# A change to a kernel

A Trainium2 kernel in raw Bass. Each change is traced through the code before it is run; then its result is given, and at the end why.

## The inputs

From the reference program:

~~~python
kernel_name = 'mk_decoder_postln_d1_seqx_r2_c5ebb8'
~~~

The reference program's inputs, by name, type and shape:

~~~text
x: float32 [16, 512, 512]
ctx_1024: float32 [16, 77, 512]
mask_BxSxS2_bk0: bool [16, 512, 77]
L0_attn_W_q: float32 [512, 512]
L0_attn_W_k: float32 [512, 512]
L0_attn_W_v: float32 [512, 512]
L0_attn_W_o: float32 [512, 512]
L0_attn_beta_param: float32 [16]
L0_xattn_Wq: float32 [512, 512]
L0_xattn_bq: float32 [512]
L0_xattn_Wk: float32 [512, 512]
L0_xattn_bk: float32 [512]
L0_xattn_Wv: float32 [512, 512]
L0_xattn_bv: float32 [512]
L0_xattn_Wo: float32 [512, 512]
L0_xattn_bo: float32 [512]
L0_ffn_w_gate: float32 [1536, 512]
L0_ffn_w_up: float32 [1536, 512]
L0_ffn_w_down: float32 [512, 1536]
~~~

## The kernel

This version passes the check below. Parts that the changes do not touch are left out, as marked.

~~~python
from contextlib import ExitStack
import concourse.bass as bass
from concourse import mybir
F32 = mybir.dt.float32
F32R = mybir.dt.float32r
BF16 = mybir.dt.bfloat16
I16 = mybir.dt.int16
U16 = mybir.dt.uint16
U8 = mybir.dt.uint8
I32 = mybir.dt.int32
ALU = mybir.AluOpType
ACT = mybir.ActivationFunctionType
AX = mybir.AxisListType.X
RMAX = bass.bass_isa.ReduceOp.max
P = 128
D = 512
HID = 1536
TB = 512
# ... lines 19 to 24 left out
CTX = 77
# ... lines 26 to 38 left out
def split_weights_stage(nc, jobs, tag, prefetch):
    with ExitStack() as ctx:
        def sem(name):
            return nc.alloc_semaphore(f"{tag}_{name}")
        raw = ctx.enter_context(nc.sbuf_tensor(f"{tag}_raw", [P, 2, D // P, D], F32))
        loaded = [sem("loaded0"), sem("loaded1")]
        hi_done, lo_done = sem("hi_done"), sem("lo_done")
# ... lines 46 to 64 left out
def self_phase(nc, ident, identb, x, x_t, x1, w, beta, NB):
    K = D // P
# ... lines 67 to 72 left out
    with ExitStack() as ctx:
        def sb(name, shape, dt=F32):
            return ctx.enter_context(nc.sbuf_tensor("a_" + name, shape, dt))
        def ps(name, shape):
            return ctx.enter_context(nc.psum_tensor("a_" + name, shape, F32))
        def sem(name):
            return nc.alloc_semaphore("a_" + name)
        wq, wk, wv, wo = ((sb(f"w{n}_hi", [P, K, D], F32R), sb(f"w{n}_lo", [P, K, D], F32R)) for n in "qkvo")
        x_in = sb("x_in", [P, K, TB])
        x_loaded = sem("x_loaded")
# ... lines 83 to 118 left out
        stored = [sem(f"stored{u}") for u in range(2)]
        N = 4 * NB
# ... lines 121 to 154 left out
        def _(sp):
            sp.dma_start(beta_b[:, :], beta).then_inc(s["beta_loaded"], 16)
            def load_x(c):
                sp.wait_ge(s["x_lo_done"], c * 4)
                fetch_x(sp, c)
# ... lines 160 to 181 left out
        def _(pe):
# ... lines 183 to 193 left out
            def project(c, u, i, bank):
# ... lines 195 to 198 left out
                xt_hi, xt_lo = xt[u]
# ... lines 200 to 458 left out
        def _(dve):
# ... lines 460 to 489 left out
            def peaks(n):
                dve.wait_ge(s["scored"], n + 1)
                nc.vector.tensor_reduce(top[:, :, 0:K], score[:, :, 0:K * S].rearrange("p h (f e) -> p h f e", e=S), AX, ALU.max).then_inc(s["topped"], 1)
# ... lines 493 to 508 left out
            def spread(n):
                dve.wait_ge(s["top_turned"], n + 1)
                wait(dve, s["flipped"], n)
                nc.vector.tensor_tensor(top_t[:, :, :], score[:, 0, K * S:K * S + P].unsqueeze(1).broadcast_to([P, K, P]),
                                        minus[:, :].unsqueeze(2).broadcast_to([P, K, P]), ALU.mult).then_inc(s["top_moved"], 1)
# ... lines 514 to 580 left out
def cross_phase(nc, ident, identb, x1, x2, ctx_t, mask, w, bq, bk, bv, bo, x_top, NB):
    K = D // P
    XH = 8
    HD = D // XH
    C = CTX
    CP = C + 1
    SCALE = HD ** -0.5
    with ExitStack() as ctx:
        def sb(name, shape, dt=F32):
            return ctx.enter_context(nc.sbuf_tensor("x_" + name, shape, dt))
        def ps(name, shape):
            return ctx.enter_context(nc.psum_tensor("x_" + name, shape, F32))
        def sem(name):
            return nc.alloc_semaphore("x_" + name)
# ... lines 595 to 598 left out
        x_loaded, c_loaded, m_loaded = sem("x_loaded"), sem("c_loaded"), sem("m_loaded")
# ... lines 600 to 611 left out
        xt_hi, xt_lo = sb("xt_hi", [P, K, TB], F32R), sb("xt_lo", [P, K, TB], F32R)
# ... lines 613 to 625 left out
        total, rec = sb("total", [P, 2, XH]), sb("rec", [P, 2, XH])
# ... lines 627 to 641 left out
        stored = [sem(f"stored{u}") for u in range(2)]
        N = 4 * NB
        block = ctx.enter_context(nc.Block())
        @block.sync
        def _(sp):
# ... lines 647 to 650 left out
            def load_x(b):
                wait(sp, s["x_turned"], b * 4)
                fetch_x(sp, b)
# ... lines 654 to 902 left out
                    nc.vector.tensor_reduce(top[:, r, g::2], score[:, g, 0:4 * C].rearrange("p (f c) -> p f c", f=4), AX, ALU.max).then_inc(s["topped"], 1)
# ... lines 904 to 979 left out
def gate_stage(nc, ident, x_top, x2, gate, xt_kept, w_gate, w_up, wg_hi, wg_lo, wu_hi, wu_lo, xt_hi, xt_lo, xs, gate_top, gate_max, NBLK):
    K = D // P
    J = HID // P
    NG = J // 4
    G = D // QBLOCK
    with ExitStack() as ctx:
        def sb(name, shape, dt=F32):
            return ctx.enter_context(nc.sbuf_tensor("ga_" + name, shape, dt))
        def sem(name):
            return nc.alloc_semaphore("ga_" + name)
        x_in = sb("x_in", [P, 4, D])
        x_int = sb("x_int", [P, 4, D], I16)
        xt_int = sb("xt_int", [P, 2, K, TB], I16)
        stage = sb("stage", [P, NG, 4, TB])
        part, total = sb("part", [P, 1]), sb("total", [P, 1])
        w_in, w_int, w_deq = sb("w_in", [P, 2, D]), sb("w_int", [P, 2, D], I16), sb("w_deq", [P, 2, D])
        w_top, w_scale, w_inv = sb("w_top", [P, 2, G]), sb("w_scale", [P, 2, G]), sb("w_inv", [P, 2, G])
        acc = ctx.enter_context(nc.psum_tensor("ga_acc", [P, 4, TB], F32))
# ... lines 998 to 1000 left out
        x_loaded, x_rounded, x_ready = sem("x_loaded"), sem("x_rounded"), sem("x_ready")
        turned, moved, hi_done, lo_done = sem("turned"), sem("moved"), sem("hi_done"), sem("lo_done")
        products, evacuated, topped = sem("products"), sem("evacuated"), sem("topped")
        stored = [sem(f"stored{s}") for s in range(NG)]
        x_stored = [sem(f"x_stored{u}") for u in range(2)]
        w_loaded = [sem(f"w_loaded{u}") for u in range(2)]
        w_topped, w_scaled, w_inverted, w_rounded = sem("w_topped"), sem("w_scaled"), sem("w_inverted"), sem("w_rounded")
# ... lines 1008 to 1012 left out
        def _(sp):
            def load_x(b):
                wait(sp, turned, b * K)
                sp.dma_start(x_in[:, :, :], x2[b]).then_inc(x_loaded, 16)
            def load_w(w):
                src, hi, lo, r = weight(w)
                if w >= 2:
                    sp.wait_ge(w_rounded, w - 1)
                sp.dma_start(w_in[:, w % 2, :], src[r, :, :]).then_inc(w_loaded[w % 2], 16)
# ... lines 1022 to 1085 left out
        def _(act):
# ... lines 1087 to 1098 left out
            def high_w(w):
                src, hi, lo, r = weight(w)
                act.wait_ge(w_turned, w + 1)
                nc.scalar.activation(hi[:, :, r * P:(r + 1) * P], w_psum[:, w % 2, :].rearrange("p (k m) -> p k m", k=K), ACT.Copy).then_inc(w_hi_done, 1)
# ... lines 1103 to 1108 left out
            for b in range(NBLK):
                more = b + 1 < NBLK
                for j in range(J):
# ... lines 1112 to 1117 left out
                    if b >= 1 and j % 4 == 0:
                        act.wait_ge(stored[j // 4], b * 16)
                    nc.scalar.activation(stage[:, j // 4, j % 4, :], acc[:, n % 4, :], ACT.Copy, scale=xs[:, 1:2]).then_inc(evacuated, 1)
# ... lines 1121 to 1127 left out
        def _(pool):
            pool.wait_ge(reduced, 1)
            nc.gpsimd.partition_all_reduce(total[:, :], part[:, :], P, RMAX).then_inc(everywhere, 1)
        @block.vector
        def _(dve):
# ... lines 1133 to 1135 left out
            def low(b):
                dve.wait_ge(hi_done, b + 1)
                nc.vector.tensor_tensor(xt_lo[b % 2][:, :, :], xt_int[:, b % 2, :, :], xt_hi[b % 2][:, :, :], ALU.subtract).then_inc(lo_done, 1)
            def grouped(tile):
                return tile.rearrange("p (g e) -> p g e", e=QBLOCK)
            def spread(tile, w):
                return tile[:, w % 2, :].unsqueeze(2).broadcast_to([P, G, QBLOCK])
            def quantise(w):
                dve.wait_ge(w_loaded[w % 2], 16 * (w // 2 + 1))
                nc.vector.tensor_reduce(w_top[:, w % 2, :], grouped(w_in[:, w % 2, :]), AX, ALU.max, apply_absolute_value=True).then_inc(w_topped, 1)
                dve.wait_ge(w_topped, w + 1)
                if w >= 2:
                    dve.wait_ge(w_dequant, w - 1)
                nc.vector.tensor_scalar(w_scale[:, w % 2, :], w_top[:, w % 2, :], 1.0 / WQMAX, 1e-12, ALU.mult, ALU.max).then_inc(w_scaled, 1)
                dve.wait_ge(w_scaled, w + 1)
                nc.vector.reciprocal(w_inv[:, w % 2, :], w_scale[:, w % 2, :]).then_inc(w_inverted, 1)
                dve.wait_ge(w_inverted, w + 1)
                nc.vector.tensor_tensor(grouped(w_int[:, w % 2, :]), grouped(w_in[:, w % 2, :]), spread(w_inv, w), ALU.mult).then_inc(w_rounded, 1)
                dve.wait_ge(w_rounded, w + 1)
                if w >= 2:
                    dve.wait_ge(w_turned, w - 1)
                nc.vector.tensor_tensor(grouped(w_deq[:, w % 2, :]), grouped(w_int[:, w % 2, :]), spread(w_scale, w), ALU.mult).then_inc(w_dequant, 1)
            def low_w(w):
                src, hi, lo, r = weight(w)
                dve.wait_ge(w_hi_done, w + 1)
                nc.vector.tensor_tensor(lo[:, :, r * P:(r + 1) * P], w_psum[:, w % 2, :].rearrange("p (k m) -> p k m", k=K),
                                        hi[:, :, r * P:(r + 1) * P], ALU.subtract).then_inc(w_lo_done, 1)
            nc.vector.tensor_reduce(part[:, :], x_top[:, :], AX, ALU.max).then_inc(reduced, 1)
# ... lines 1164 to 1167 left out
            nc.vector.tensor_copy(xs[:, 0:1], total[:, :]).then_inc(xs_done, 1)
            nc.vector.tensor_scalar(xs[:, 1:2], total[:, :], 1.0 / QMAX, 1e-12, ALU.mult, ALU.max).then_inc(xs_done, 1)
            dve.wait_ge(xs_done, 2)
            nc.vector.reciprocal(xs[:, 2:3], xs[:, 1:2]).then_inc(xs_done, 1)
            float_x(0)
            low(0)
            for b in range(NBLK):
                more = b + 1 < NBLK
                for j in range(J):
# ... lines 1177 to 1182 left out
                        float_x(b + 1)
                    dve.wait_ge(evacuated, n + 1)
                    nc.vector.tensor_reduce(gate_max[:, n:n + 1], stage[:, j // 4, j % 4, :], AX, ALU.max)
                    nc.vector.tensor_reduce(gate_top[:, n:n + 1], stage[:, j // 4, j % 4, :], AX, ALU.max,
                                            apply_absolute_value=True).then_inc(topped, 1)
                    if j == 5 and 1 <= b <= J:
                        quantise(J + b - 1)
                    if j == 9 and more:
# ... lines 1191 to 1216 stand in the diff
        g_rounded, sig_done, s_rounded, silu_done, h_rounded = sem("g_rounded"), sem("sig_done"), sem("s_rounded"), sem("silu_done"), sem("h_rounded")
# ... lines 1218 to 1226 stand in the diff
        all_s, all_silu, all_topped = sem("all_s"), sem("all_silu"), sem("all_topped")
        all_loaded = [sem(f"all_loaded{u}") for u in range(2)]
# ... lines 1229 to 1242 stand in the diff
                if i >= 2:
                    sp.wait_ge(g_rounded, i - 1)
                sp.dma_start(flat(g_in, i), group(gate, i)).then_inc(g_loaded[i % 2], 16)
# ... lines 1246 to 1258 stand in the diff
                    load_any(0, q)
                with sp.Fori(0, NBLK // 2 - 1) as c:
                    for q in range(2 * NG):
                        sp.wait_ge(all_rounded, c * 2 * NG + q + 1)
                        load_any(c * 2 + (q + 2) // NG, q + 2)
                for q in range(2 * NG - 2):
                    sp.wait_ge(all_rounded, N - 2 * NG + q + 1)
                    load_any(NBLK - 2 + (q + 2) // NG, q + 2)
                sp.wait_ge(all_rounded, N)
# ... lines 1268 to 1289 stand in the diff
                wait(pe, lo_done, b)
                for j in range(J):
                    n = b * J + j
                    if n >= 8:
                        pe.wait_ge(evacuated, n - 7)
                    for k in range(K):
                        for m, (w, x) in enumerate(((wu_hi, xt_hi[1 - b % 2]), (wu_hi, xt_lo[1 - b % 2]), (wu_lo, xt_hi[1 - b % 2]))):
                            mm = nc.tensor.matmul(acc[:, n % 8, :], w[:, k, j * P:(j + 1) * P], x[:, k, :],
                                                  start=(k == 0 and m == 0), stop=(k == K - 1 and m == 2))
                    mm.then_inc(products, 1)
        @block.scalar
        def _(act):
            def high(b):
# ... lines 1303 to 1309 stand in the diff
                    act.wait_ge(h_rounded, i - 1)
                    act.wait_ge(abs_done, i - 1)
                nc.scalar.activation(sig[:, i % 2, :], g_int[:, i % 2, :], ACT.Sigmoid, scale=ms[:, 1:2]).then_inc(sig_done, 1)
            def round_h(i):
# ... lines 1314 to 1326 stand in the diff
            act.wait_ge(peak_g_done, 1)
            nc.scalar.activation(peak_sig[:, :], peak_g[:, :], ACT.Sigmoid, scale=ms[:, 1:2]).then_inc(peak_sig_done, 1)
            act.wait_ge(below_done, 1)
            with act.If(act.value_load(below[0:1, 0:1], min_val=0, max_val=1) == 1):
                with act.Fori(0, NBLK // 2) as c:
                    for q in range(2 * NG):
                        act.wait_ge(all_loaded[q % 2], (c * NG + q // 2) * 16 + 16)
                        act.wait_ge(all_topped, c * 2 * NG + q + 1)
                        nc.scalar.activation(g_int[:, q % 2, :], g_in[:, q % 2, :], ACT.Copy, scale=ms[:, 0:1]).then_inc(all_rounded, 1)
                        act.wait_ge(all_rounded, c * 2 * NG + q + 1)
                        nc.scalar.activation(sig[:, q % 2, :], g_int[:, q % 2, :], ACT.Sigmoid, scale=ms[:, 1:2]).then_inc(all_sig, 1)
            for i in range(N):
                b, s = i // NG, i % NG
# ... lines 1340 to 1348 stand in the diff
                        high(b + 1)
                    if j == 2 and i >= 1:
                        round_h(i - 1)
                    if j == 3 and i >= 1:
                        absolute(i - 1)
            round_h(N - 1)
            absolute(N - 1)
        @block.gpsimd
        def _(pool):
            pool.wait_ge(reduced, 2)
            nc.gpsimd.partition_all_reduce(total[:, 0:2], part[:, 0:2], P, RMAX).then_inc(everywhere, 1)
            pool.wait_ge(reduced, 3)
            nc.gpsimd.partition_all_reduce(total[:, 2:3], part[:, 2:3], P, RMAX).then_inc(everywhere, 1)
            for i in range(N):
                pool.wait_ge(g_loaded[i % 2], i // 2 * 16 + 16)
                if i >= 2:
                    pool.wait_ge(silu_done, i - 1)
                nc.gpsimd.tensor_scalar(g_int[:, i % 2, :], g_in[:, i % 2, :], ms[:, 0:1], 1.0, ALU.mult, ALU.mult).then_inc(g_rounded, 1)
        @block.vector
# ... lines 1368 to 1374 stand in the diff
            nc.vector.tensor_scalar(ms[:, 1:2], total[:, 0:1], 1.0 / QMAX, 1e-12, ALU.mult, ALU.max).then_inc(gs_done, 1)
            dve.wait_ge(gs_done, 1)
            nc.vector.reciprocal(ms[:, 0:1], ms[:, 1:2]).then_inc(gs_done, 1)
            dve.wait_ge(peak_sig_done, 1)
            nc.vector.tensor_scalar(peak_s[:, :], peak_sig[:, :], SIG_ONE, SIG_ONE - 1.0, ALU.mult, ALU.min).then_inc(peak_s_done, 1)
            dve.wait_ge(peak_s_done, 1)
            nc.vector.scalar_tensor_tensor(peak[:, :], peak_g[:, :], ms[:, 1:2], peak_s[:, :], ALU.mult, ALU.mult).then_inc(peak_done, 1)
            dve.wait_ge(peak_done, 1)
            nc.vector.tensor_copy(silu_top[:, :], peak[:, 0:1].broadcast_to([P, silu_top.shape[1]])).then_inc(top_set, 1)
            nc.vector.tensor_scalar(below[:, :], peak[:, :], SILU_NEG * SIG_ONE, None, ALU.is_lt).then_inc(below_done, 1)
            dve.wait_ge(below_done, 1)
            dve.wait_ge(top_set, 1)
            with dve.If(dve.value_load(below[0:1, 0:1], min_val=0, max_val=1) == 1):
                dve.sem_inc(all_topped, 2)
                with dve.Fori(0, NBLK // 2) as c:
                    for q in range(2 * NG):
                        n = c * 2 * NG + q
                        dve.wait_ge(all_sig, n + 1)
                        nc.vector.tensor_scalar(s_int[:, q % 2, :], sig[:, q % 2, :], SIG_ONE, SIG_ONE - 1.0, ALU.mult, ALU.min).then_inc(all_s, 1)
                        dve.wait_ge(all_s, n + 1)
                        nc.vector.scalar_tensor_tensor(sig[:, q % 2, :], g_int[:, q % 2, :], ms[:, 1:2], s_int[:, q % 2, :], ALU.mult, ALU.mult).then_inc(all_silu, 1)
                        dve.wait_ge(all_silu, n + 1)
                        nc.vector.tensor_reduce(silu_top[:, bass.ds(n, 1)], sig[:, q % 2, :], AX, ALU.max,
                                                apply_absolute_value=True).then_inc(all_topped, 1)
                dve.wait_ge(all_topped, N + 2)
            nc.vector.tensor_reduce(part[:, 2:3], silu_top[:, :], AX, ALU.max).then_inc(reduced, 1)
            low(1)
            dve.wait_ge(everywhere, 2)
            nc.vector.tensor_scalar(ms[:, 6:7], total[:, 2:3], 1.0 / SIG_ONE / QMAX, 1e-12, ALU.mult, ALU.max).then_inc(hs_done, 1)
            dve.wait_ge(hs_done, 1)
            nc.vector.reciprocal(ms[:, 2:3], ms[:, 6:7]).then_inc(hs_done, 1)
            dve.wait_ge(hs_done, 2)
            nc.vector.tensor_scalar(ms[:, 2:3], ms[:, 2:3], ms[:, 1:2], 1.0 / SIG_ONE, ALU.mult, ALU.mult).then_inc(hs_done, 1)
            for i in range(N):
                b, s = i // NG, i % NG
# ... lines 1410 to 1425 stand in the diff
    N = NBLK * NG
# ... lines 1427 to 1452 stand in the diff
        def group(tensor, i):
            return tensor[ORDER[i // NG], :, 4 * (i % NG):4 * (i % NG) + 4, :]
        def slot(tiles, i):
            return tiles[i // NG % 2][:, 4 * (i % NG):4 * (i % NG) + 4, :]
        def wide(tile, i):
# ... lines 1458 to 1481 stand in the diff
                pe.wait_ge(w_dequant, w + 1)
                if w >= 2:
                    pe.wait_ge(w_lo_done, w - 1)
                for k in range(K):
                    last = nc.tensor.transpose(w_psum[:, w % 2, k * P:(k + 1) * P], w_deq[:, w % 2, k * P:(k + 1) * P], ident[:, :])
                last.then_inc(w_turned, 1)
        @block.scalar
        def _(act):
            def high(w):
                r, c = STEPS[w]
# ... lines 1492 to 1503 stand in the diff
        def _(pool):
            pool.wait_ge(reduced, 1)
            nc.gpsimd.partition_all_reduce(total[:, :], part[:, :], P, RMAX).then_inc(everywhere, 1)
        @block.vector
        def _(dve):
            def grouped(tile):
                return tile.rearrange("p (g e) -> p g e", e=QBLOCK)
# ... lines 1511 to 1518 stand in the diff
                nc.vector.tensor_scalar(w_scale[:, w % 2, :], w_top[:, w % 2, :], 1.0 / WQMAX, 1e-12, ALU.mult, ALU.max).then_inc(w_scaled, 1)
                dve.wait_ge(w_scaled, w + 1)
# ... lines 1521 to 1527 stand in the diff
                nc.vector.tensor_tensor(grouped(w_deq[:, w % 2, :]), grouped(w_int[:, w % 2, :]), spread(w_scale, w), ALU.mult).then_inc(w_dequant, 1)
            def low(w):
                r, c = STEPS[w]
                dve.wait_ge(w_hi_done, w + 1)
                nc.vector.tensor_tensor(wd_lo[:, c * K:(c + 1) * K, r * P:(r + 1) * P], w_psum[:, w % 2, :].rearrange("p (k m) -> p k m", k=K),
                                        wd_hi[:, c * K:(c + 1) * K, r * P:(r + 1) * P], ALU.subtract).then_inc(w_lo_done, 1)
            nc.vector.tensor_reduce(part[:, :], up_top[:, :], AX, ALU.max).then_inc(reduced, 1)
            dve.wait_ge(everywhere, 1)
            nc.vector.tensor_scalar(us[:, :], total[:, :], 1.0 / QMAX, 1e-12, ALU.mult, ALU.max).then_inc(us_done, 1)
            dve.wait_ge(us_done, 1)
            nc.vector.reciprocal(ms[:, 3:4], us[:, :]).then_inc(us_done, 1)
# ... lines 1539 to 1545 stand in the diff
                                               prod_top[:, i:i + 1]).then_inc(topped, 1)
                w = i // 3
                if i % 3 == 0 and 2 <= w < W + 2:
                    low(w - 2)
                if i % 3 == 1 and w < W:
                    peak(w)
                if i % 3 == 2 and w < W:
                    quantise(w)
def down_stage(nc, h_in, u_in, up, silu, x2, out, wd_hi, wd_lo, ms, prod_top, NBLK):
    J = HID // P
    with ExitStack() as ctx:
        def sb(name, shape, dt=F32):
            return ctx.enter_context(nc.sbuf_tensor("dn_" + name, shape, dt))
        def sem(name):
            return nc.alloc_semaphore("dn_" + name)
        u_int = sb("u_int", [P, 2, J, TB], I16)
        p_int = sb("p_int", [P, 2, J, P], I16)
        o_hi, o_lo = sb("o_hi", [P, 2, J, P], F32R), sb("o_lo", [P, 2, J, P], F32R)
        x_in = sb("x_in", [P, 2, D])
        y = sb("y", [P, 2, D])
        st, mv, var = sb("st", [P, 2, 6]), sb("mv", [P, 2, 2]), sb("var", [P, 2, 1])
        rstd, half = sb("rstd", [P, 2, 1]), sb("half", [P, 1])
        acc = ctx.enter_context(nc.psum_tensor("dn_acc", [P, 4, D], F32))
        u_loaded = [sem(f"u_loaded{u}") for u in range(2)]
        h_loaded = [sem(f"h_loaded{u}") for u in range(2)]
        part, total = sb("part", [P, 1]), sb("total", [P, 1])
        s = {n: sem(n) for n in "reduced everywhere ps_done half_set u_rounded rounded hi_done lo_done products added stats stats_seen aggr var_done powed normed".split()}
        x_loaded = [sem(f"x_loaded{u}") for u in range(2)]
        stored = [sem(f"stored{u}") for u in range(2)]
        N = 4 * NBLK
        block = ctx.enter_context(nc.Block())
        @block.sync
        def _(sp):
            def load_u(b):
                sp.wait_ge(s["u_rounded"], b - 1)
                sp.dma_start(u_in[b % 2][:, :, :], up[b]).then_inc(u_loaded[b % 2], 16)
            def load_h(b):
                sp.wait_ge(s["rounded"], 4 * (b - 1))
                sp.dma_start(h_in[b % 2][:, :, :], silu[b]).then_inc(h_loaded[b % 2], 16)
            def load_x(n):
                wait(sp, s["added"], n - 1)
                sp.dma_start(x_in[:, n % 2, :], x2[n // 4, :, n % 4, :]).then_inc(x_loaded[n % 2], 16)
            def store(n):
                sp.wait_ge(s["normed"], n + 1)
                sp.dma_start(out[n // 4, :, n % 4, :], y[:, n % 2, :]).then_inc(stored[n % 2], 16)
            for n in range(N):
                load_x(n)
                if n == 0 and NBLK > 2:
# ... lines 1594 to 1596 left out
                if n % 4 == 2 and n // 4 + 3 < NBLK:
# ... lines 1598 to 1602 left out
            for u in range(2):
                sp.wait_ge(stored[u], 8 * N)
        @block.scalar
        def _(act):
            def round_u(b):
                if b >= 2:
                    act.wait_ge(u_loaded[b % 2], b // 2 * 16)
                    act.wait_ge(s["rounded"], 4 * (b - 1))
                nc.scalar.activation(u_int[:, b % 2, :, :], u_in[b % 2][:, :, :], ACT.Copy, scale=ms[:, 3:4]).then_inc(s["u_rounded"], 1)
            round_u(0)
            for n in range(N):
                act.wait_ge(s["rounded"], n + 1)
                wait(act, s["products"], n - 1)
                nc.scalar.activation(o_hi[:, n % 2, :, :], p_int[:, n % 2, :, :], ACT.Copy).then_inc(s["hi_done"], 1)
                if n % 4 == 1 and n // 4 + 1 < NBLK:
                    round_u(n // 4 + 1)
        @block.tensor
        def _(pe):
            for n in range(N):
                pe.wait_ge(s["lo_done"], n + 1)
                wait(pe, s["added"], n - 3)
                for j in range(J):
                    for m, (o, w) in enumerate(((o_hi, wd_hi), (o_hi, wd_lo), (o_lo, wd_hi))):
                        mm = nc.tensor.matmul(acc[:, n % 4, :], o[:, n % 2, j, :], w[:, j, :],
# ... lines 1627 to 1629 left out
        def _(pool):
            nc.gpsimd.memset(half[:, :], -0.5).then_inc(s["half_set"], 1)
            pool.wait_ge(s["reduced"], 1)
            nc.gpsimd.partition_all_reduce(total[:, :], part[:, :], P, RMAX).then_inc(s["everywhere"], 1)
# ... lines 1634 to 1638 left out
        def _(dve):
            def product(n):
                b, cols = n // 4, slice(n % 4 * P, (n % 4 + 1) * P)
                if n % 4 == 0:
                    dve.wait_ge(s["u_rounded"], b + 1)
                    if b >= 2:
                        dve.wait_ge(h_loaded[b % 2], b // 2 * 16)
                wait(dve, s["hi_done"], n - 1)
                wait(dve, s["lo_done"], n - 1)
                nc.vector.scalar_tensor_tensor(p_int[:, n % 2, :, :], h_in[b % 2][:, :, cols], ms[:, 4:5], u_int[:, b % 2, :, cols],
                                               ALU.mult, ALU.mult).then_inc(s["rounded"], 1)
            def low(n):
                dve.wait_ge(s["hi_done"], n + 1)
                nc.vector.tensor_tensor(o_lo[:, n % 2, :, :], p_int[:, n % 2, :, :], o_hi[:, n % 2, :, :], ALU.subtract).then_inc(s["lo_done"], 1)
            def add(n):
                r = n % 2
                dve.wait_ge(s["products"], n + 1)
                dve.wait_ge(x_loaded[r], n // 2 * 16 + 16)
                wait(dve, stored[r], n // 2 * 16)
                nc.vector.scalar_tensor_tensor(y[:, r, :], acc[:, n % 4, :], ms[:, 5:6], x_in[:, r, :], ALU.mult, ALU.add).then_inc(s["added"], 1)
# ... lines 1659 to 1665 left out
            def norm(n):
                r = n % 2
                dve.wait_ge(s["powed"], n + 1)
                nc.vector.tensor_scalar(y[:, r, :], y[:, r, :], mv[:, r, 0:1], rstd[:, r, :], ALU.subtract, ALU.mult).then_inc(s["normed"], 1)
            nc.vector.tensor_reduce(part[:, :], prod_top[:, :], AX, ALU.max).then_inc(s["reduced"], 1)
            dve.wait_ge(s["everywhere"], 1)
            nc.vector.tensor_tensor(ms[:, 5:6], total[:, :], ms[:, 7:8], ALU.mult).then_inc(s["ps_done"], 1)
            dve.wait_ge(s["ps_done"], 1)
            nc.vector.tensor_scalar(ms[:, 5:6], ms[:, 5:6], 1.0 / QMAX, 1e-12, ALU.mult, ALU.max).then_inc(s["ps_done"], 1)
            dve.wait_ge(s["ps_done"], 2)
            nc.vector.reciprocal(ms[:, 4:5], ms[:, 5:6]).then_inc(s["ps_done"], 1)
            dve.wait_ge(s["ps_done"], 3)
            nc.vector.tensor_tensor(ms[:, 4:5], ms[:, 4:5], ms[:, 7:8], ALU.mult).then_inc(s["ps_done"], 1)
# ... lines 1679 to 1683 left out
                    product(n + 1)
                if n >= 2:
                    norm(n - 2)
                if n >= 1:
                    add(n - 1)
            norm(N - 2)
            add(N - 1)
            norm(N - 1)
# ... lines 1692 to 1698 stand in the diff
        gate_top, up_top = sb("gate_top", [P, NBLK * J]), sb("up_top", [P, NBLK * J])
        silu_top, prod_top = sb("silu_top", [P, NBLK * J // 4]), sb("prod_top", [P, NBLK * J // 4])
        gate_max = sb("gate_max", [P, NBLK * J])
        with ExitStack() as c2:
            wu_hi, wu_lo = (c2.enter_context(nc.sbuf_tensor("ffn_" + n, [P, K, HID], F32R)) for n in ("wu_hi", "wu_lo"))
            xt_hi, xt_lo = ([c2.enter_context(nc.sbuf_tensor(f"ffn_xt_{n}{u}", [P, K, TB], F32R)) for u in range(2)] for n in ("hi", "lo"))
# ... lines 1705 to 1715 stand in the diff
        zeroed, filled = nc.alloc_semaphore("id_zeroed"), nc.alloc_semaphore("id_filled")
        block = ctx.enter_context(nc.Block())
        @block.gpsimd
        def _(pool):
            for n, tile in enumerate(tiles):
                nc.gpsimd.memset(tile[:, :], 0.0).then_inc(zeroed, 1)
                pool.wait_ge(zeroed, n + 1)
# ... lines 1723 to 1725 left out
def bass_infini_decoder(nc, x, x_t, ctx_t, mask, aq, ak, av, ao, beta, xq, bq, xk, bk, xv, bv, xo, bo, w_gate, w_up, w_down, out):
    NB = x.shape[0] // TB
    scratch = {name: nc.dram_tensor(name, shape, dt, kind="Internal").ap() for name, shape, dt in
               (("x1", list(x.shape), F32), ("x2", list(x.shape), F32), ("gate", [NB, P, HID // P, TB], F32), ("up", [NB, P, HID // P, TB], F32),
                ("silu", [NB, P, HID // P, TB], I16), ("silu_abs", [NB, P, HID // P, TB], I16), ("x2_t", [NB, P, D // P, TB], I16))}
    def tokens(a):
        return a.rearrange("(b t p) d -> b p t d", t=TB // P, p=P)
    def rows(a):
        return a.rearrange("(k p) n -> p k n", p=P)
    with ExitStack() as ctx:
        ident = ctx.enter_context(nc.sbuf_tensor("ident", [P, P], F32))
        identb = ctx.enter_context(nc.sbuf_tensor("identb", [P, P], BF16))
        x_top = ctx.enter_context(nc.sbuf_tensor("x2_top", [P, NB * TB // P], F32))
        identity_stage(nc, (ident, identb))
        with nc.cleanup_on_exit():
            self_phase(nc, ident, identb, tokens(x), x_t, tokens(scratch["x1"]), [rows(w) for w in (aq, ak, av, ao)],
                       beta.broadcast_to([P, beta.shape[1]]), NB)
        with nc.cleanup_on_exit():
            cross_phase(nc, ident, identb, tokens(scratch["x1"]), tokens(scratch["x2"]), ctx_t, mask, [rows(w) for w in (xq, xk, xv, xo)],
                        bq, bk, bv.broadcast_to([P, D]), bo.broadcast_to([P, D]), x_top, NB)
        with nc.cleanup_on_exit():
            ffn_phase(nc, ident, tokens(scratch["x2"]), scratch["gate"], scratch["up"], scratch["silu"], scratch["silu_abs"], scratch["x2_t"], tokens(out),
                      *(w.rearrange("(r p) c -> r p c", p=P) for w in (w_gate, w_up, w_down)), x_top, NB)
def kernel(**inputs):
# ... lines 1750 to 1755 left out
    B, T, width = x.shape
    K, SEG = width // 128, 64
    ctx = given["ctx_1024"]
    C = ctx.shape[1]
    def columns(bias):
        return bias.reshape(K, 128).T
    layouts = {
        "x": x.reshape(B * T, width),
        "x_t": x.reshape(B, T // 128, 2, SEG, width)[:, :, ::-1].reshape(B, T, K, 128).transpose(0, 2, 3, 1),
        "ctx_t": ctx.transpose(0, 2, 1).reshape(B, K, 128, C),
        "mask": given["mask_BxSxS2_bk0"].reshape(B, T // 128, 128, C),
# ... lines 1767 to 1781 left out
        "w_down": given["L0_ffn_w_down"],
# ... lines 1783 to 1785 left out
    for name, a in layouts.items():
        a = _np.ascontiguousarray(a)
        arrays["in_" + name] = a
        args.append(nc.dram_tensor("in_" + name, a.shape, _mybir.dt.from_np(a.dtype), kind="ExternalInput").ap())
# ... lines 1790 to 1793 left out
~~~

## The check

Each version is built for the chip and then run in the instruction-level simulator with its race detector on. The run must end, and the outputs must be finite and agree with the reference within bounds. A version can fail by a data race, a semaphore race, a deadlock, NaN or inf, wrong values, a read of memory that it has not written, or a refusal by the build. The simulator fills memory that was never written with NaN and refuses most reads of bytes that still belong to an earlier tile.

## Change 1, to the kernel above

~~~diff
--- before.py
+++ after.py
@@ -1191,26 +1191,29 @@
                         low(b + 1)
                     if j == 10 and 1 <= b <= J:
                         low_w(J + b - 1)
-def up_stage(nc, gate, xt_kept, up, silu, silu_abs, wu_hi, wu_lo, xt_hi, xt_lo, xs, ms, gate_top, gate_max, silu_top, up_top, NBLK):
+def up_stage(nc, gate, xt_kept, up, silu, silu_abs, u_ring, h_ring, wu_hi, wu_lo, xt_hi, xt_lo, xs, ms, gate_top, gate_max, silu_top, up_top, NBLK):
     K = D // P
     J = HID // P
     NG = J // 4
     F = 4 * TB
     N = NBLK * NG
+    R = 2 * NG
     ORDER = [NBLK - 1, *range(NBLK - 1)]
+    ABS_STORED = [i for i in range(N - R) if ORDER[i // NG] >= 2]
     with ExitStack() as ctx:
         def sb(name, shape, dt=F32):
             return ctx.enter_context(nc.sbuf_tensor("up_" + name, shape, dt))
         def sem(name):
             return nc.alloc_semaphore("up_" + name)
-        xt_int = sb("xt_int", [P, 2, K, TB], I16)
-        stage = sb("stage", [P, 4, 4, TB])
+        xt_int = sb("xt_int", [P, K, TB], I16)
         g_in, sig = sb("g_in", [P, 2, F]), sb("sig", [P, 2, F])
-        g_int, s_int, h_int = sb("g_int", [P, 2, F], I16), sb("s_int", [P, 2, F], U16), sb("h_int", [P, 2, F], I16)
-        h_abs = sb("h_abs", [P, 2, F], I16)
-        part, total = sb("part", [P, 3]), sb("total", [P, 3])
+        g_int, h_int = sb("g_int", [P, 2, F], I16), sb("h_int", [P, 2, F], I16)
+        s_int = h_int[:, :, :].bitcast(U16)
+        sums = sb("sums", [P, 6])
+        part, total = sums[:, 0:3], sums[:, 3:6]
         peak_g, peak_s = sb("peak_g", [P, 1], I16), sb("peak_s", [P, 1], U16)
-        peak_sig, peak, below = sb("peak_sig", [P, 1]), sb("peak", [P, 1]), sb("below", [P, 1], I32)
+        peaks, below = sb("peaks", [P, 2]), sb("below", [P, 1], I32)
+        peak_sig, peak = peaks[:, 0:1], peaks[:, 1:2]
         acc = ctx.enter_context(nc.psum_tensor("up_acc", [P, 8, TB], F32))
         hi_done, lo_done = sem("hi_done"), sem("lo_done")
         products, evacuated, topped = sem("products"), sem("evacuated"), sem("topped")
@@ -1218,9 +1221,9 @@
         x_loaded = [sem(f"x_loaded{u}") for u in range(2)]
         g_loaded = [sem(f"g_loaded{u}") for u in range(2)]
         h_stored = [sem(f"h_stored{u}") for u in range(2)]
-        a_stored = [sem(f"a_stored{u}") for u in range(2)]
+        a_stored = [sem(f"a_stored{s}") for s in range(R)]
         abs_done = sem("abs_done")
-        u_stored = [sem(f"u_stored{s}") for s in range(4)]
+        u_stored = [sem(f"u_stored{s}") for s in range(R)]
         reduced, everywhere, gs_done, hs_done = sem("reduced"), sem("everywhere"), sem("gs_done"), sem("hs_done")
         peak_g_done, peak_sig_done, peak_s_done, peak_done = sem("peak_g_done"), sem("peak_sig_done"), sem("peak_s_done"), sem("peak_done")
         top_set, below_done, all_rounded, all_sig = sem("top_set"), sem("below_done"), sem("all_rounded"), sem("all_sig")
@@ -1229,14 +1232,16 @@
         block = ctx.enter_context(nc.Block())
         def group(tensor, i):
             return tensor[ORDER[i // NG], :, 4 * (i % NG):4 * (i % NG) + 4, :]
+        def stage(i, j):
+            return u_ring[i // NG % 2][:, 4 * (i % NG) + j, :]
         def flat(tile, i):
             return tile[:, i % 2, :].rearrange("p (j t) -> p j t", j=4)
         @block.sync
         def _(sp):
             def load_x(b):
-                if b >= 3:
-                    sp.wait_ge(lo_done, b - 2)
-                sp.dma_start(xt_int[:, b % 2, :, :], xt_kept[ORDER[b]]).then_inc(x_loaded[b % 2], 16)
+                if b >= 2:
+                    sp.wait_ge(lo_done, b - 1)
+                sp.dma_start(xt_int[:, :, :], xt_kept[ORDER[b]]).then_inc(x_loaded[b % 2], 16)
             def load_any(b, q):
                 sp.dma_start(flat(g_in, q), gate[bass.ds(b, 1), :, 4 * (q % NG):4 * (q % NG) + 4, :].rearrange("b p j t -> p (b j) t")).then_inc(all_loaded[q % 2], 16)
             def load_g(i):
@@ -1246,13 +1251,13 @@
             def store_h(i):
                 sp.wait_ge(h_rounded, i + 1)
                 sp.dma_start(group(silu, i), flat(h_int, i)).then_inc(h_stored[i % 2], 16)
-                sp.wait_ge(abs_done, i + 1)
-                sp.dma_start(group(silu_abs, i), flat(h_abs, i)).then_inc(a_stored[i % 2], 16)
+                if i in ABS_STORED:
+                    sp.wait_ge(abs_done, i + 1)
+                    sp.dma_start(group(silu_abs, i), h_ring[:, i % R, :].rearrange("p (j t) -> p j t", j=4)).then_inc(a_stored[i % R], 16)
             def store_u(i):
                 sp.wait_ge(topped, 4 * i + 4)
-                sp.dma_start(group(up, i), stage[:, i % 4, :, :]).then_inc(u_stored[i % 4], 16)
+                sp.dma_start(group(up, i), u_ring[i // NG % 2][:, 4 * (i % NG):4 * (i % NG) + 4, :]).then_inc(u_stored[i % R], 16)
             load_x(1)
-            load_x(2)
             sp.wait_ge(below_done, 1)
             with sp.If(sp.value_load(below[0:1, 0:1], min_val=0, max_val=1) == 1):
                 for q in range(2):
@@ -1268,22 +1273,22 @@
             load_g(0)
             load_g(1)
             for i in range(N):
-                if i % NG == 1 and 3 <= i // NG + 2 < NBLK:
-                    load_x(i // NG + 2)
                 if i >= 1 and i + 1 < N:
                     load_g(i + 1)
                 if i >= 1:
                     store_u(i - 1)
                 if i >= 2:
                     store_h(i - 2)
+                if i % NG == 2 and i // NG + 2 < NBLK:
+                    load_x(i // NG + 2)
             store_h(N - 2)
             store_h(N - 1)
             store_u(N - 1)
             for u in range(2):
                 sp.wait_ge(h_stored[u], 16 * N // 2)
-                sp.wait_ge(a_stored[u], 16 * N // 2)
-            for s in range(4):
-                sp.wait_ge(u_stored[s], 16 * N // 4)
+            for s in range(R):
+                sp.wait_ge(a_stored[s], 16 * sum(i % R == s for i in ABS_STORED))
+                sp.wait_ge(u_stored[s], 16 * N // R)
         @block.tensor
         def _(pe):
             for b in range(NBLK):
@@ -1303,7 +1308,7 @@
                 act.wait_ge(x_loaded[b % 2], (b + 1) // 2 * 16)
                 if b >= 2:
                     act.wait_ge(products, (b - 1) * J)
-                nc.scalar.activation(xt_hi[1 - b % 2][:, :, :], xt_int[:, b % 2, :, :], ACT.Copy).then_inc(hi_done, 1)
+                nc.scalar.activation(xt_hi[1 - b % 2][:, :, :], xt_int[:, :, :], ACT.Copy).then_inc(hi_done, 1)
             def sigmoid(i):
                 act.wait_ge(g_rounded, i + 1)
                 if i >= 2:
@@ -1314,13 +1319,12 @@
                 act.wait_ge(silu_done, i + 1)
                 if i == 0:
                     act.wait_ge(hs_done, 3)
-                if i >= 2:
-                    act.wait_ge(h_stored[i % 2], i // 2 * 16)
                 nc.scalar.activation(h_int[:, i % 2, :], sig[:, i % 2, :], ACT.Copy, scale=ms[:, 2:3]).then_inc(h_rounded, 1)
             def absolute(i):
-                if i >= 2:
-                    act.wait_ge(a_stored[i % 2], i // 2 * 16)
-                nc.scalar.activation(h_abs[:, i % 2, :], sig[:, i % 2, :], ACT.Abs, scale=ms[:, 2:3]).then_inc(abs_done, 1)
+                stored = sum(n % R == i % R for n in ABS_STORED if n < i)
+                if stored:
+                    act.wait_ge(a_stored[i % R], stored * 16)
+                nc.scalar.activation(h_ring[:, i % R, :], sig[:, i % 2, :], ACT.Abs, scale=ms[:, 2:3]).then_inc(abs_done, 1)
             high(1)
             act.wait_ge(gs_done, 2)
             nc.scalar.activation(peak_g[:, :], total[:, 1:2], ACT.Copy, scale=ms[:, 0:1]).then_inc(peak_g_done, 1)
@@ -1340,9 +1344,9 @@
                 for j in range(4):
                     n = 4 * i + j
                     act.wait_ge(products, n + 1)
-                    if j == 0 and i >= 4:
-                        act.wait_ge(u_stored[i % 4], i // 4 * 16)
-                    nc.scalar.activation(stage[:, i % 4, j, :], acc[:, n % 8, :], ACT.Copy, scale=xs[:, 1:2]).then_inc(evacuated, 1)
+                    if j == 0 and i >= R:
+                        act.wait_ge(u_stored[i % R], i // R * 16)
+                    nc.scalar.activation(stage(i, j), acc[:, n % 8, :], ACT.Copy, scale=xs[:, 1:2]).then_inc(evacuated, 1)
                     if j == (0 if i else 3):
                         sigmoid(i)
                     if j == 1 and s == 1 and b >= 1 and b + 1 < NBLK:
@@ -1368,7 +1372,7 @@
         def _(dve):
             def low(b):
                 dve.wait_ge(hi_done, b)
-                nc.vector.tensor_tensor(xt_lo[1 - b % 2][:, :, :], xt_int[:, b % 2, :, :], xt_hi[1 - b % 2][:, :, :], ALU.subtract).then_inc(lo_done, 1)
+                nc.vector.tensor_tensor(xt_lo[1 - b % 2][:, :, :], xt_int[:, :, :], xt_hi[1 - b % 2][:, :, :], ALU.subtract).then_inc(lo_done, 1)
             nc.vector.tensor_reduce(part[:, 0:1], gate_top[:, :], AX, ALU.max).then_inc(reduced, 1)
             nc.vector.tensor_reduce(part[:, 1:2], gate_max[:, :], AX, ALU.max).then_inc(reduced, 1)
             dve.wait_ge(everywhere, 1)
@@ -1410,16 +1414,18 @@
                 for j in range(4):
                     n = 4 * i + j
                     dve.wait_ge(evacuated, n + 1)
-                    nc.vector.tensor_reduce(up_top[:, n:n + 1], stage[:, i % 4, j, :], AX, ALU.max,
+                    nc.vector.tensor_reduce(up_top[:, n:n + 1], stage(i, j), AX, ALU.max,
                                             apply_absolute_value=True).then_inc(topped, 1)
                     if j == 0:
                         dve.wait_ge(sig_done, i + 1)
+                        if i >= 2:
+                            dve.wait_ge(h_stored[i % 2], i // 2 * 16)
                         nc.vector.tensor_scalar(s_int[:, i % 2, :], sig[:, i % 2, :], SIG_ONE, SIG_ONE - 1.0, ALU.mult, ALU.min).then_inc(s_rounded, 1)
                         dve.wait_ge(s_rounded, i + 1)
                         nc.vector.tensor_tensor(sig[:, i % 2, :], g_int[:, i % 2, :], s_int[:, i % 2, :], ALU.mult).then_inc(silu_done, 1)
                     if j == 2 and s == 1 and b >= 1 and b + 1 < NBLK:
                         low(b + 1)
-def product_top_stage(nc, ident, up, silu, silu_abs, ms, up_top, prod_top, h_in, u_in, w_down, wd_hi, wd_lo, NBLK):
+def product_top_stage(nc, ident, up, silu, silu_abs, ms, up_top, prod_top, h_in, u_in, h_abs, w_down, wd_hi, wd_lo, NBLK):
     J = HID // P
     NG = J // 4
     F = 4 * TB
@@ -1427,26 +1433,28 @@
     R = 2 * NG
     K = D // P
     G = D // QBLOCK
-    ORDER = [*range(2, NBLK), 0, 1]
+    ORDER = [NBLK - 3, NBLK - 2, *range(2, NBLK - 3), NBLK - 1, 0, 1]
     STEPS = [(r, c) for r in range(w_down.shape[0]) for c in range(w_down.shape[2] // D)]
     W = len(STEPS)
+    C = W // w_down.shape[0]
     with ExitStack() as ctx:
         def sb(name, shape, dt=F32):
             return ctx.enter_context(nc.sbuf_tensor("pt_" + name, shape, dt))
         def sem(name):
             return nc.alloc_semaphore("pt_" + name)
-        h_abs, u_abs = sb("h_abs", [P, R, F], I16), sb("u_abs", [P, 2, F], I16)
+        u_abs = sb("u_abs", [P, 2, F], I16)
         prod = sb("prod", [P, 2, F])
         part, total, us = sb("part", [P, 1]), sb("total", [P, 1]), sb("us", [P, 1])
-        w_in, w_int, w_deq = sb("w_in", [P, 4, D]), sb("w_int", [P, 2, D], I16), sb("w_deq", [P, 2, D])
+        w_in, w_int, w_deq = sb("w_in", [P, W, D]), sb("w_int", [P, 2, D], I16), sb("w_deq", [P, 2, D])
         w_top, w_scale, w_inv = sb("w_top", [P, 2, G]), sb("w_scale", [P, 2, G]), sb("w_inv", [P, 2, G])
         w_psum = ctx.enter_context(nc.psum_tensor("pt_w_psum", [P, 2, D], F32))
         h_loaded = [sem(f"h_loaded{s}") for s in range(R)]
         u_loaded = [sem(f"u_loaded{s}") for s in range(R)]
         u_ready, topped = sem("u_ready"), sem("topped")
         h_kept = [sem(f"h_kept{u}") for u in range(2)]
+        h_ready = sem("h_ready")
         reduced, everywhere, us_done = sem("reduced"), sem("everywhere"), sem("us_done")
-        w_loaded = [sem(f"w_loaded{s}") for s in range(4)]
+        w_loaded = [sem(f"w_loaded{r}") for r in range(w_down.shape[0])]
         w_topped, w_scaled, w_inverted, w_rounded = sem("w_topped"), sem("w_scaled"), sem("w_inverted"), sem("w_rounded")
         w_dequant, w_turned, w_hi_done, w_lo_done = sem("w_dequant"), sem("w_turned"), sem("w_hi_done"), sem("w_lo_done")
         block = ctx.enter_context(nc.Block())
@@ -1458,24 +1466,19 @@
             return tile[:, i % 2, :].rearrange("p (j t) -> p j t", j=4)
         @block.sync
         def _(sp):
-            def load_w(w):
-                r, c = STEPS[w]
-                if w >= 4:
-                    sp.wait_ge(w_rounded, w - 3)
-                sp.dma_start(w_in[:, w % 4, :], w_down[r, :, c * D:(c + 1) * D]).then_inc(w_loaded[w % 4], 16)
-            for i in range(N):
-                if i >= R:
-                    sp.wait_ge(u_ready, i - R + 1)
+            def load_w(r):
+                sp.dma_start(w_in[:, r * C:(r + 1) * C, :], w_down[r].rearrange("p (c d) -> p c d", c=C)).then_inc(w_loaded[r], 16)
+            load_w(0)
+            for u in range(2):
+                sp.dma_start(h_in[u][:, :, :], silu[u]).then_inc(h_kept[u], 16)
+            for r in range(1, w_down.shape[0]):
+                load_w(r)
+            for i in range(R, N):
+                sp.wait_ge(u_ready, i - R + 1)
+                sp.dma_start(slot(u_in, i), group(up, i)).then_inc(u_loaded[i % R], 16)
+                if i < N - R:
                     sp.wait_ge(topped, i - R + 1)
-                sp.dma_start(slot(u_in, i), group(up, i)).then_inc(u_loaded[i % R], 16)
-                sp.dma_start(h_abs[:, i % R, :].rearrange("p (j t) -> p j t", j=4), group(silu_abs, i)).then_inc(h_loaded[i % R], 16)
-                if i in (N // 3, 2 * N // 3):
-                    u = i // (N // 3) - 1
-                    sp.dma_start(h_in[u][:, :, :], silu[u]).then_inc(h_kept[u], 16)
-                if i % 3 == 0 and i // 3 < W:
-                    load_w(i // 3)
-            for u in range(2):
-                sp.wait_ge(h_kept[u], 16)
+                    sp.dma_start(h_abs[:, i % R, :].rearrange("p (j t) -> p j t", j=4), group(silu_abs, i)).then_inc(h_loaded[i % R], 16)
         @block.tensor
         def _(pe):
             for w in range(W):
@@ -1492,12 +1495,22 @@
                 act.wait_ge(w_turned, w + 1)
                 nc.scalar.activation(wd_hi[:, c * K:(c + 1) * K, r * P:(r + 1) * P],
                                      w_psum[:, w % 2, :].rearrange("p (k m) -> p k m", k=K), ACT.Copy).then_inc(w_hi_done, 1)
+            def absolute(i):
+                u = i // NG - (NBLK - 2)
+                if i % NG == 0:
+                    act.wait_ge(h_kept[u], 16)
+                act.wait_ge(topped, i - R + 1)
+                nc.scalar.activation(h_abs[:, i % R, :].rearrange("p (j t) -> p j t", j=4), h_in[u][:, 4 * (i % NG):4 * (i % NG) + 4, :],
+                                     ACT.Abs).then_inc(h_ready, 1)
             act.wait_ge(us_done, 3)
             for i in range(N):
-                act.wait_ge(u_loaded[i % R], i // R * 16 + 16)
+                if i >= R:
+                    act.wait_ge(u_loaded[i % R], i // R * 16)
                 if i >= 2:
                     act.wait_ge(topped, i - 1)
                 nc.scalar.activation(wide(u_abs, i), slot(u_in, i), ACT.Abs, scale=ms[:, 3:4]).then_inc(u_ready, 1)
+                if N - R <= i + 1 < N:
+                    absolute(i + 1)
                 if i % 3 == 2 and i >= 5 and i // 3 - 1 < W:
                     high(i // 3 - 1)
         @block.gpsimd
@@ -1511,8 +1524,8 @@
             def spread(tile, w):
                 return tile[:, w % 2, :].unsqueeze(2).broadcast_to([P, G, QBLOCK])
             def peak(w):
-                dve.wait_ge(w_loaded[w % 4], 16 * (w // 4 + 1))
-                nc.vector.tensor_reduce(w_top[:, w % 2, :], grouped(w_in[:, w % 4, :]), AX, ALU.max, apply_absolute_value=True).then_inc(w_topped, 1)
+                dve.wait_ge(w_loaded[w // C], 16)
+                nc.vector.tensor_reduce(w_top[:, w % 2, :], grouped(w_in[:, w, :]), AX, ALU.max, apply_absolute_value=True).then_inc(w_topped, 1)
                 dve.wait_ge(w_topped, w + 1)
                 if w >= 2:
                     dve.wait_ge(w_dequant, w - 1)
@@ -1521,7 +1534,7 @@
                 nc.vector.reciprocal(w_inv[:, w % 2, :], w_scale[:, w % 2, :]).then_inc(w_inverted, 1)
             def quantise(w):
                 dve.wait_ge(w_inverted, w + 1)
-                nc.vector.tensor_tensor(grouped(w_int[:, w % 2, :]), grouped(w_in[:, w % 4, :]), spread(w_inv, w), ALU.mult).then_inc(w_rounded, 1)
+                nc.vector.tensor_tensor(grouped(w_int[:, w % 2, :]), grouped(w_in[:, w, :]), spread(w_inv, w), ALU.mult).then_inc(w_rounded, 1)
                 dve.wait_ge(w_rounded, w + 1)
                 if w >= 2:
                     dve.wait_ge(w_turned, w - 1)
@@ -1539,7 +1552,10 @@
             nc.vector.tensor_tensor(ms[:, 7:8], ms[:, 6:7], us[:, :], ALU.mult).then_inc(us_done, 1)
             for i in range(N):
                 dve.wait_ge(u_ready, i + 1)
-                dve.wait_ge(h_loaded[i % R], i // R * 16 + 16)
+                if i >= N - R:
+                    dve.wait_ge(h_ready, i - (N - R) + 1)
+                elif i >= R:
+                    dve.wait_ge(h_loaded[i % R], i // R * 16)
                 if i >= 2:
                     dve.wait_ge(topped, i - 1)
                 nc.vector.tensor_tensor_reduce(prod[:, i % 2, :], h_abs[:, i % R, :], u_abs[:, i % 2, :], 1.0, 0.0, ALU.mult, ALU.max,
@@ -1692,7 +1708,7 @@
 def ffn_phase(nc, ident, x2, gate, up, silu, silu_abs, xt_kept, out, w_gate, w_up, w_down, x_top, NBLK):
     K = D // P
     J = HID // P
-    with ExitStack() as ctx:
+    with ExitStack() as ctx, ExitStack() as rings:
         def sb(name, shape, dt=F32):
             return ctx.enter_context(nc.sbuf_tensor("ffn_" + name, shape, dt))
         xs, ms = sb("xs", [P, 4]), sb("ms", [P, 8])
@@ -1705,11 +1721,13 @@
             with ExitStack() as c3:
                 wg_hi, wg_lo = (c3.enter_context(nc.sbuf_tensor("ffn_" + n, [P, K, HID], F32R)) for n in ("wg_hi", "wg_lo"))
                 gate_stage(nc, ident, x_top, x2, gate, xt_kept, w_gate, w_up, wg_hi, wg_lo, wu_hi, wu_lo, xt_hi, xt_lo, xs, gate_top, gate_max, NBLK)
-            up_stage(nc, gate, xt_kept, up, silu, silu_abs, wu_hi, wu_lo, xt_hi, xt_lo, xs, ms, gate_top, gate_max, silu_top, up_top, NBLK)
+            u_in = [ctx.enter_context(nc.sbuf_tensor(f"ffn_u_in{u}", [P, J, TB], F32, side="right")) for u in range(2)]
+            h_ring = rings.enter_context(nc.sbuf_tensor("ffn_h_ring", [P, 2 * J // 4, 4 * TB], I16, side="right"))
+            up_stage(nc, gate, xt_kept, up, silu, silu_abs, u_in, h_ring, wu_hi, wu_lo, xt_hi, xt_lo, xs, ms, gate_top, gate_max, silu_top, up_top, NBLK)
         h_in = [sb(f"h_in{u}", [P, J, TB], I16) for u in range(2)]
-        u_in = [sb(f"u_in{u}", [P, J, TB]) for u in range(2)]
         wd_hi, wd_lo = (sb(n, [P, J, D], F32R) for n in ("wd_hi", "wd_lo"))
-        product_top_stage(nc, ident, up, silu, silu_abs, ms, up_top, prod_top, h_in, u_in, w_down, wd_hi, wd_lo, NBLK)
+        product_top_stage(nc, ident, up, silu, silu_abs, ms, up_top, prod_top, h_in, u_in, h_ring, w_down, wd_hi, wd_lo, NBLK)
+        rings.close()
         down_stage(nc, h_in, u_in, up, silu, x2, out, wd_hi, wd_lo, ms, prod_top, NBLK)
 def identity_stage(nc, tiles):
     with ExitStack() as ctx:
~~~

### Trace

1. Hunks in order.
 - up_stage header: new `u_ring`, `h_ring`; `R = 2 * NG`, `ABS_STORED`. `xt_int` becomes one slot; `stage` and `h_abs` go; `s_int` becomes a U16 view of `h_int`; `part`/`total` and `peak_sig`/`peak` become slices.
 - Semaphores: `a_stored` and `u_stored` per ring slot (R each).
 - `stage(i, j)` helper; `load_x` wait; `store_h` conditional; `store_u` from the ring; `load_x(2)` moves into the loop; final waits.
 - ACT: `high`, `round_h` (wait removed), `absolute`, evacuation target and wait.
 - DVE: `low`, the reduce source, a new `h_stored` wait before `s_int`.
 - product_top_stage: `h_abs` passed in, new ORDER, `w_in` with W slots, `h_ready`, SP loop, ACT `absolute`, DVE waits.
 - ffn_phase: right-side `u_in`, `h_ring`, `rings.close()`.

2. Sizes. J = 12, NG = 3, R = 6, K = 4. `quantise(J + b - 1)` for `1 <= b <= J` needs b to reach 12 for all of `w_up`, and `NBLK // 2` loops need an even count. NBLK = 16 and N = 48 serve as the worked case. ORDER in product_top is [13, 14, 2..12, 15, 0, 1], 16 distinct blocks.

3. Does the single `xt_int` get overwritten early? `load_x(1)` has no wait and no earlier user. `load_x(2)` runs at SP i=2 and waits `lo_done` 1; `low(1)` stands before DVE's main loop. `low(b)` waits `hi_done` b, so `lo_done` covers ACT's read too. `load_x(3)` at i=5 waits `lo_done` 2, from `low(2)` in DVE group 4, j=2; SP has already passed `store_u(4)`, topped 20. `high(2)` in ACT group 4 needs `x_loaded[0]` 16, issued at SP i=2. The last, `load_x(15)`, is at i=41 with `lo_done` 14 from group 40. No cycle, and each load follows its readers.

4. `s_int` over `h_int`. DVE writes half i%2 in group i after `dve.wait_ge(h_stored[i % 2], i // 2 * 16)`: i=2 waits 16, so store 0 has landed, and hence `round_h(0)` has finished. DVE reads `s_int` in the silu op; `round_h(i)` then waits `silu_done` i+1 before writing. That replaces the removed ACT wait. In the earlier If pass, `s_int` is used on DVE alone, with `all_silu` waits before the loop.

5. Can that DVE wait deadlock? DVE group i needs `store_h(i-2)`, in SP iteration i after `load_g(i+1)` (g_rounded i) and `store_u(i-1)` (topped 4i, groups to i-1). `h_rounded` i-1 comes from ACT group i-1, j=2. GpSimd's rounding of group i-1 needs only `silu_done` i-2. Nothing there waits for DVE group i. The conditional `abs_done` i-1 comes from ACT group i-1, j=3. For i=47, `store_h(45)` is in iteration 47.

6. u ring. `stage(i, j)` uses tile i//3%2, rows 4*(i%3)+j: six distinct slots. ACT at i=6 waits `u_stored[0]` 16; i=47 waits `u_stored[5]` 7*16=112. Each store follows `topped`, so DVE has read too. The final wait is 16*48//6 = 128, eight stores per slot: consistent.

7. h ring. Positions 0 and 3..13 are stored (blocks 15, 2..12); positions 1 and 2 are blocks 0 and 1. `absolute(6)` waits `a_stored[0]` 16 (n=0). `absolute(9)` has stored=0 in slot 3: the earlier writer i=3 was ACT and had no reader. Is the rewrite ordered? The sigmoid step holds `act.wait_ge(abs_done, i - 1)`, so ACT has waited for its own earlier write by group 10, where `absolute(9)` runs. `absolute(42)` waits for every stored n<42 in slot 0: 0,12,18,24,30,36, six stores, 96. The SP end counts use the same set. `sig` reuse is still guarded by `abs_done`.

8. What stays in the rings? Up positions 14 and 15 are blocks 13 and 14, in tiles 0 and 1 and h slots 0..5. Product positions 0 and 1 are blocks 13 and 14 in those same slots. So i<6 without load waits reads bytes written by ACT in the previous block, under the same tensors. Unwritten `silu_abs` blocks are 0, 1, 13, 14; the loads cover i=6..41, blocks 2..12 and 15. No unwritten DRAM is read.

9. product_top handshakes. SP for i=6 waits `u_ready` 1 and `topped` 1, and loads; ACT waits `u_loaded[0]` 6//6*16=16, DVE `h_loaded[0]` 16. At i=41 both wait 6*16=96. At i=47 `u_loaded[5]` waits 112, the seventh load, while h uses `h_ready` 6. `absolute(42)` runs in ACT iteration 41 and waits `topped` 37, already passed by the `topped` 40 wait there. It waits `h_kept[0]`; `absolute(45)` has u=1 and waits `h_kept[1]`. So both `h_in` loads are complete before stage end, covering the removed SP waits. Positions 14, 15 place blocks 0, 1 in `u_in[0]`, `u_in[1]`, which down_stage expects.

10. Values: `h_in` holds rounded int16 silu, and Abs of it equals the Abs rounding of the same scaled value under sign-symmetric rounding. The Trainium skill does not state the rounding mode; these feed a maximum only. ACT reading and writing int16 in SBUF is the form already used by `u_int` and `h_int`.

11. Weights: w = r*3+c. `load_w(r)` fills slots 3r..3r+2; `peak(w)` waits `w_loaded[w // C]` 16. Four loads, twelve slots, no reuse, so dropping the `w_rounded` wait on SP is harmless.

12. Space in up_stage, per partition: wu 49152, xt 32768, u_in 49152, h_ring 24576, `xt_int` 4096, `g_in` 16384, `sig` 16384, `g_int` 8192, `h_int` 8192: 208896. Long-lived small tiles: 512+256+256+16+32+3*768+2*192 = 3760. Stage small tiles: 24+2+2+8+4 = 40. Total 212696 against about 208 KiB usable (the Trainium skill's SBUF page). Rounded to 32 bytes per tile, the smalls are 3776+160, total 212832, leaving next to nothing. It fits, tightly; builder constants and any coarser padding are not visible. product_top: 73728+24576+49152+8192+16384+24576+2048+4096 = 202752 plus about 4 KiB, 206.8 thousand bytes: fits.

13. Lifetimes. `h_ring` is the last right-side allocation and `rings.close()` frees it first, after its last reader stage; `u_in` stays in `ctx` for down_stage. `peaks` and `sums` slices keep disjoint columns for their writers. Rank-2 slices still match every `[:, :]` use.

14. Weighing: no ordering, count or value fault found. The riskiest new access is DVE writing `s_int` over `h_int`, closed by `dve.wait_ge(h_stored[i % 2], i // 2 * 16)`. The remaining doubt is the narrow margin in up_stage, which would show as a build refusal. The forecast is a pass.

Verdict before the run: it passes the check (chance of passing: 83 in 100).

### Result

The version passed the check.

## Why change 1 passed

A near version failed with a semaphore race:

~~~text
SemaphoreRace: SP (I-30977) waits for semaphore $196 pt_w_loaded >= 16, which can be met by SP (I-30972) (incremented it to 16) and also by SP (I-30973) (incremented it to 32): on hardware the wait may pass after either.
~~~

From that version to this one:

~~~diff
--- before.py
+++ after.py
@@ -1437,4 +1437,5 @@
     STEPS = [(r, c) for r in range(w_down.shape[0]) for c in range(w_down.shape[2] // D)]
     W = len(STEPS)
+    C = W // w_down.shape[0]
     with ExitStack() as ctx:
         def sb(name, shape, dt=F32):
@@ -1454,5 +1455,5 @@
         h_ready = sem("h_ready")
         reduced, everywhere, us_done = sem("reduced"), sem("everywhere"), sem("us_done")
-        w_loaded = sem("w_loaded")
+        w_loaded = [sem(f"w_loaded{r}") for r in range(w_down.shape[0])]
         w_topped, w_scaled, w_inverted, w_rounded = sem("w_topped"), sem("w_scaled"), sem("w_inverted"), sem("w_rounded")
         w_dequant, w_turned, w_hi_done, w_lo_done = sem("w_dequant"), sem("w_turned"), sem("w_hi_done"), sem("w_lo_done")
@@ -1466,12 +1467,11 @@
         @block.sync
         def _(sp):
-            for r, c in STEPS[:2]:
-                sp.dma_start(w_in[:, r * w_down.shape[2] // D + c, :], w_down[r, :, c * D:(c + 1) * D]).then_inc(w_loaded, 16)
+            def load_w(r):
+                sp.dma_start(w_in[:, r * C:(r + 1) * C, :], w_down[r].rearrange("p (c d) -> p c d", c=C)).then_inc(w_loaded[r], 16)
+            load_w(0)
             for u in range(2):
                 sp.dma_start(h_in[u][:, :, :], silu[u]).then_inc(h_kept[u], 16)
-            for w, (r, c) in enumerate(STEPS):
-                if w >= 2:
-                    sp.wait_ge(w_loaded, 16 * w - 16)
-                    sp.dma_start(w_in[:, w, :], w_down[r, :, c * D:(c + 1) * D]).then_inc(w_loaded, 16)
+            for r in range(1, w_down.shape[0]):
+                load_w(r)
             for i in range(R, N):
                 sp.wait_ge(u_ready, i - R + 1)
@@ -1525,5 +1525,5 @@
                 return tile[:, w % 2, :].unsqueeze(2).broadcast_to([P, G, QBLOCK])
             def peak(w):
-                dve.wait_ge(w_loaded, 16 * (w + 1))
+                dve.wait_ge(w_loaded[w // C], 16)
                 nc.vector.tensor_reduce(w_top[:, w % 2, :], grouped(w_in[:, w, :]), AX, ALU.max, apply_absolute_value=True).then_inc(w_topped, 1)
                 dve.wait_ge(w_topped, w + 1)
~~~

Replacing the four-slot weight ring by `w_in` with W slots let the loads run ahead, so the risk lay in which completion a wait counts. `w_loaded` is now one semaphore per row r. Each receives one increment of 16, from `load_w(r)`, and `peak` waits `w_loaded[w // C]` for 16, so only that load can satisfy it. With the 4 rows and 3 columns implied by `wd_hi`'s indexing, 4 loads fill 12 slots with no reuse, and no wait on SP is needed.

The near version used one `w_loaded`. It issued two loads, then at w = 2 ran `sp.wait_ge(w_loaded, 16 * w - 16)`, a wait for 16. The message names that pair: SP's I-30972 raised it to 16 and I-30973 to 32, and either can come first. The message reports SP's wait. `peak(0)`, waiting for 16 on the same semaphore, likely had the same fault and would matter more, since it guards a read of the data (not run).

The deciding rule follows from the message and the Trainium skill's DMA page: engines finish independently, so DMAs in flight together must not share a semaphore on which a wait counts only some of them. The starting kernel used `w_loaded[w % 4]`, with `w_rounded` waits before slot reuse.

The other exposed place, `s_int` over `h_int`, is kept by `dve.wait_ge(h_stored[i % 2], i // 2 * 16)`.

On a chip. No chip run of this version is shown, and a pass in the simulator leaves that open.

The trace in hindsight. The forecast was right. One sentence of step 10 is false: ACT writes `u_int` and `h_int` from the float32 tiles `u_in` and `sig` and does not read either, so they do not show a form with int16 on both sides; apart from the new `absolute` itself, the printed ACT reads of int16 are of `xt_int`, `g_int`, `peak_g` and `p_int`, with float outputs. In step 5, "needs only `silu_done` i-2" leaves out GpSimd's wait on `g_loaded`, which is harmless because `load_g(i-1)` is issued by SP iteration i-2. Neither slip changes the verdict. Step 11 covers the place where the near version broke: it has the wait on `w_loaded[w // C]` for 16, four loads and no reuse, but does not state why each load needs its own semaphore. Steps 4 and 5 close the `h_int` overlay. The counts recomputed from the code agree, including 96 for `absolute(42)`, 112 for i = 47, and 212696 bytes. They rest on 16 blocks, the value used in step 2, which `x.shape[0] // TB` gives for 16 × 512 rows. The result settles the doubt about the narrow margin, since the build accepted the version. It also settles for this check the rounding doubt of step 10.

To carry over. When a change lets several DMA loads run ahead without slot waits, check that no two loads in flight raise one semaphore on which a wait for less than their total depends.
